# A change to a kernel

A Trainium2 kernel in Tile for eight cores. Each change is traced through the code before it is run; then its result is given, and at the end why.

## The inputs

From the reference program:

~~~python
kernel_name = 'mk_decoder_preln_d1_seqx_r4_ea51df'
~~~

The reference program's inputs, by name, type and shape, before any split over the cores:

~~~text
x: bfloat16 [4, 1024, 256]
ctx_1024: bfloat16 [4, 64, 256]
L0_attn_W_qkv: bfloat16 [256, 768]
L0_attn_b_qkv: bfloat16 [768]
L0_attn_W_out: bfloat16 [256, 256]
L0_attn_b_out: bfloat16 [256]
L0_xattn_Wq: bfloat16 [256, 256]
L0_xattn_bq: bfloat16 [256]
L0_xattn_Wk: bfloat16 [256, 256]
L0_xattn_bk: bfloat16 [256]
L0_xattn_Wv: bfloat16 [256, 256]
L0_xattn_bv: bfloat16 [256]
L0_xattn_Wo: bfloat16 [256, 256]
L0_xattn_bo: bfloat16 [256]
L0_ffn_W_fc: bfloat16 [1024, 256]
L0_ffn_ln_w: bfloat16 [1024]
L0_ffn_ln_b: bfloat16 [1024]
L0_ffn_W_proj: bfloat16 [256, 1024]
~~~

## The kernel

This version passes the check below.

~~~python
import numpy as np
import concourse.bass as bass
from concourse import mybir
F32 = mybir.dt.float32
BF16 = mybir.dt.bfloat16
ACTF = mybir.ActivationFunctionType
ALU = mybir.AluOpType
AXX = mybir.AxisListType.X
P = 128
E = 256
H = 16
D = 16
HID = 1024
LN_EPS = 1e-5
ALL8 = ("core_a", "core_b", "hbm")
def input_shard_spec():
    return {
        "x": (("core_a", "core_b"), "hbm", None),
        "ctx_1024": (("core_a", "core_b"), None, None),
        "L0_ffn_W_fc": (ALL8, None),
        "L0_ffn_W_proj": (None, ALL8),
        "L0_ffn_ln_w": (ALL8,),
        "L0_ffn_ln_b": (ALL8,),
    }
def peer(arm, src_rank, dst_rank):
    from concourse.libnrt import PhysicalAddress, get_dma_mask_from_physical, logical_to_physical_core_id
    base = arm.logical - arm.logical % 8
    src = logical_to_physical_core_id(base + src_rank, arm.node_id_4)
    dst = logical_to_physical_core_id(base + dst_rank, arm.node_id_4)
    pa = PhysicalAddress.from_phys(dst, node_id=arm.node_id_4)
    return pa.pnc, pa.rid, get_dma_mask_from_physical(src, dst)
def kernel(tc, ins, outs):
    from contextlib import ExitStack
    with ExitStack() as st:
        build(tc, ins, outs[0], st)
def build(tc, ins, out, st):
    nc = tc.nc
    V, A, T, G = nc.vector, nc.scalar, nc.tensor, nc.gpsimd
    cpool = st.enter_context(tc.tile_pool(name="const", bufs=1))
    wpool = st.enter_context(tc.tile_pool(name="work", bufs=2))
    ppool = st.enter_context(tc.tile_pool(name="probs", bufs=8))
    psS = st.enter_context(tc.tile_pool(name="psS", bufs=2, space=bass.MemoryType.PSUM))
    psO = st.enter_context(tc.tile_pool(name="psO", bufs=1, space=bass.MemoryType.PSUM))
    psM = st.enter_context(tc.tile_pool(name="psM", bufs=2, space=bass.MemoryType.PSUM))
    def misc(shape, dt=F32):
        return psM.tile(shape, dt, name="misc")
    def bigp(shape):
        return psS.tile(shape, F32, name="S")
    def const(shape, dt, name):
        return cpool.tile(shape, dt, name=name)
    A.preload_act_table_set("natural_log_exp_and_others")
    xv = ins["x"][0].rearrange("(p t) d -> p t d", t=4)
    xt = [const([P, n, E], BF16, f"xt{i}") for i, n in enumerate((1, 1, 2))]
    xs = [xt[0][:, 0, :], xt[1][:, 0, :], xt[2][:, 0, :], xt[2][:, 1, :]]
    hm = np.zeros((P, 140), np.float32)
    hm[:, :128] = np.eye(P)
    for p in range(P):
        hm[p, 128 + p // 16] = 1.0
        hm[p, 136 + p // 16 % 4] = 1.0
    import ml_dtypes
    cst_d = nc.inline_tensor(hm.astype(ml_dtypes.bfloat16), name="cst_d")
    cst = const([P, 140], BF16, "cst")
    ident = cst[:, 0:128]
    wq = ins["L0_attn_W_qkv"][:, :].rearrange("(k p) n -> p k n", p=P)
    wqkv = [const([P, 2, E], BF16, f"wqkv{i}") for i in range(3)]
    borow = const([1, E], BF16, "borow")
    nc.sync.dma_start(out=xt[0][:], in_=xv[:, 0:1, :])
    A.dma_start(out=wqkv[0][:], in_=wq[:, :, 0:256])
    nc.sync.dma_start(out=cst[:], in_=cst_d[:, :])
    bqc = const([P, 2], BF16, "bqc")
    A.dma_start(out=bqc[:], in_=ins["L0_attn_b_qkv"][0:256].rearrange("(c p) -> p c", p=P))
    nc.sync.dma_start(out=xt[1][:], in_=xv[:, 1:2, :])
    A.dma_start(out=wqkv[1][:], in_=wq[:, :, 256:512])
    nc.sync.dma_start(out=xt[2][:], in_=xv[:, 2:4, :])
    nc.sync.dma_start(out=wqkv[2][:], in_=wq[:, :, 512:768])
    epsc = const([P, 1], F32, "epsc")
    V.memset(epsc[:], LN_EPS)
    mhalf = const([P, 2], F32, "mhalf")
    ones_b = const([P, P], BF16, "ones_b")
    V.memset(ones_b[:], 1.0)
    ones_f = const([P, P], F32, "ones_f")
    scr = const([P, 512], BF16, "scr")
    V.memset(scr[:], 0.0)
    b2row = const([P, E], BF16, "b2row")
    bqf = const([P, 2], F32, "bqf")
    KV = [const([P, 2, 528], BF16, f"KV{g}") for g in range(4)]
    def Kap(t, c):
        return KV[t // 2][:, t % 2, c * P:(c + 1) * P]
    def Vap(t):
        return KV[t // 2][:, t % 2, 256:528].rearrange("p (h e) -> p h e", e=17)
    mask4 = const([P, 4, P], BF16, "mask4")
    mask8 = const([P, 8, P], BF16, "mask8")
    xnT = [const([P, 2, P], BF16, f"xnT{u}") for u in range(4)]
    Qm = [const([P, 2, 4, P], BF16, f"Qm{u}") for u in range(4)]
    QT = [const([P, 2, P], BF16, f"QT{u}") for u in range(4)]
    def rstd_pool(var, n, rs=None):
        if rs is None:
            rs = wpool.tile([P, n], F32, name="ln_rs")
        G.tensor_tensor(rs[:], var, mhalf[:, :n], ALU.pow)
        return rs
    def stats(t, mv):
        bs = wpool.tile([P, 6], F32, name="u_bs")
        V.bn_stats(bs[:], xs[t])
        V.bn_aggr(mv, bs[:])
    def rstd_act(mv, n):
        lg = wpool.tile([P, n], F32, name="u_lg")
        A.activation(lg[:], mv, ACTF.Ln, bias=epsc[:])
        rs = wpool.tile([P, n], F32, name="u_rs")
        A.activation(rs[:], lg[:], ACTF.Exp, scale=-0.5)
        return rs
    def unit_norm(t, mean, rs):
        xn = wpool.tile([P, E], BF16, name="u_xn")
        V.tensor_scalar(xn[:], xs[t], mean, rs, ALU.subtract, ALU.mult)
        return xn
    def unit_T(t, xn):
        tp = misc([P, 2, P], BF16)
        for k in range(2):
            T.transpose(tp[:, k, :], xn[:, k * P:(k + 1) * P], ident)
        V.tensor_copy(xnT[t][:], tp[:])
    def unit_q(t, q):
        for c in range(2):
            for k in range(2):
                T.matmul(q[:, c * P:(c + 1) * P], lhsT=wqkv[0][:, k, c * P:(c + 1) * P], rhs=xnT[t][:, k, :],
                         start=(k == 0), stop=(k == 1))
    def unit_k(t, kk):
        for c in range(2):
            for k in range(2):
                T.matmul(kk[:, c * P:(c + 1) * P], lhsT=wqkv[1][:, k, c * P:(c + 1) * P], rhs=xnT[t][:, k, :],
                         start=(k == 0), stop=(k == 1))
    def unit_v(t):
        v = misc([P, E])
        for k in range(2):
            T.matmul(v[:], lhsT=xnT[t][:, k, :], rhs=wqkv[2][:, k, :], start=(k == 0), stop=(k == 1))
        V.tensor_copy(Vap(t)[:, :, 0:16], v[:].rearrange("p (h d) -> p h d", d=16))
    def qmask(u, c):
        V.tensor_tensor(Qm[u][:, c], QT[u][:, c, :].unsqueeze(1).to_broadcast([P, 4, P]), mask4[:], ALU.mult)
    def load_w(name):
        t = const([P, 2, E], BF16, "w_" + name)
        nc.sync.dma_start(out=t[:], in_=ins[name][:, :].rearrange("(k p) n -> p k n", p=P))
        return t
    fcs = const([P, E], BF16, "fcs")
    nc.sync.dma_start(out=fcs[:], in_=ins["L0_ffn_W_fc"][:, :])
    pjs = const([P, 2, P], BF16, "pjs")
    nc.sync.dma_start(out=pjs[:], in_=ins["L0_ffn_W_proj"][:, :].rearrange("(k p) h -> p k h", p=P))
    wout = load_w("L0_attn_W_out")
    ctxt = const([64, E], BF16, "ctxt")
    nc.sync.dma_start(out=ctxt[:], in_=ins["ctx_1024"][0])
    wk2 = load_w("L0_xattn_Wk")
    wq2 = load_w("L0_xattn_Wq")
    wv2 = load_w("L0_xattn_Wv")
    wo2 = load_w("L0_xattn_Wo")
    cols = const([P, 6], BF16, "cols")
    lnwb = const([P, 2], BF16, "lnwb")
    G.dma_start(out=cols[:, 0:2], in_=ins["L0_attn_b_qkv"][512:768].rearrange("(c p) -> p c", p=P))
    boutb = const([P, E], BF16, "boutb")
    G.dma_start(out=boutb[:], in_=ins["L0_attn_b_out"][:].unsqueeze(0).to_broadcast([P, E]))
    G.dma_start(out=lnwb[:, 0:1], in_=ins["L0_ffn_ln_w"][:].unsqueeze(1))
    G.dma_start(out=lnwb[:, 1:2], in_=ins["L0_ffn_ln_b"][:].unsqueeze(1))
    def late_loads():
        G.dma_start(out=cols[:, 2:4], in_=ins["L0_xattn_bv"][:].rearrange("(c p) -> p c", p=P))
        G.dma_start(out=cols[:, 4:6], in_=ins["L0_xattn_bq"][:].rearrange("(c p) -> p c", p=P))
        G.dma_start(out=borow[:], in_=ins["L0_xattn_bo"][:].unsqueeze(0))
    W = {}
    def transpose_w(src, name):
        dst = const([P, 2, E], BF16, name)
        tp = misc([P, 2, E], BF16)
        for o in range(2):
            for k in range(2):
                T.transpose(tp[:, k, o * P:(o + 1) * P], src[:, o, k * P:(k + 1) * P], ident)
        V.tensor_copy(dst[:], tp[:])
        return dst
    def prep_x():
        lr = const([P, 2, P], BF16, "lr")
        sc = const([P, 2], F32, "bsc")
        V.tensor_scalar(sc[:], cols[:, 0:2], 1.0 / 16.0, None, ALU.mult)
        for k in range(2):
            V.tensor_scalar(lr[:, k, :], ones_b[:], sc[:, k:k + 1], None, ALU.mult)
        yield 0, .5, 2
        bp = misc([P, E])
        for k in range(2):
            T.matmul(bp[:], lhsT=lr[:, k, :], rhs=wout[:, k, :], start=(k == 0), stop=(k == 1))
        b1 = const([P, E], F32, "b1")
        V.tensor_tensor(b1[:], bp[:], boutb[:], ALU.add)
        W["b1"] = b1
        yield .26, .33, 1
        ctxT = const([P, 2, 2, 64], BF16, "ctxT")
        ctp = misc([P, 2, 64], BF16)
        for k in range(2):
            T.transpose(ctp[:, k, :], ctxt[:, k * P:(k + 1) * P], cst[0:64, 0:64])
        V.tensor_copy(ctxT[:], ctp[:].unsqueeze(2).to_broadcast([P, 2, 2, 64]))
        yield .25, .2, 1
        wkT = transpose_w(wk2, "wkT")
        yield .26, .33, 1
        K2m = const([P, 2, 8, 64], BF16, "K2m")
        k2 = misc([P, 2, 64])
        for c in range(2):
            for k in range(2):
                T.matmul(k2[:, c, :], lhsT=wkT[:, k, c * P:(c + 1) * P], rhs=ctxT[:, k, 0, :],
                         start=(k == 0), stop=(k == 1))
        k2s = const([P, 2, 64], BF16, "k2s")
        V.tensor_copy(k2s[:], k2[:])
        yield .16, .15, 1
        for c in range(2):
            V.tensor_tensor(K2m[:, c], k2s[:, c, :].unsqueeze(1).to_broadcast([P, 8, 64]),
                            mask8[:, :, 0:64], ALU.mult)
            yield 0, .34, 1
        W["wqT"] = transpose_w(wq2, "wqT")
        W["bq2"] = const([P, 2], F32, "bq2f")
        V.tensor_copy(W["bq2"][:], cols[:, 4:6])
        W["K2m"] = K2m
        yield .26, .4, 1
        wvT = transpose_w(wv2, "wvT")
        yield .26, .33, 1
        v2 = misc([P, E])
        for k in range(2):
            T.matmul(v2[:], lhsT=ctxT[:, k, :, :], rhs=wvT[:, k, :], start=(k == 0), stop=(k == 1))
        v2v = v2[:].rearrange("p (pr two d) -> p pr two d", two=2, d=16)
        for i in range(2):
            hs = slice(64 * i, 64 * i + 64)
            V.tensor_copy(V2x[hs, :, i, 0:16], v2v[hs, :, i, :])
        W["V2ok"] = 1
        yield .26, .4, 1
        W["woT"] = transpose_w(wo2, "woT")
        yield .26, .33, 1
        bp = misc([1, E])
        for k in range(2):
            T.matmul(bp[:], lhsT=cols[:, 2 + k:3 + k], rhs=W["woT"][:, k, :], start=(k == 0), stop=(k == 1))
        V.tensor_tensor(b2row[0:1, :], bp[:], borow[:], ALU.add)
        W["b2"] = b2row
        yield .35, .33, 1
    V2x = const([P, 8, 2, 17], BF16, "V2x")
    xb = const([P, 4, E], BF16, "xb")
    asum = const([P, 2], F32, "asum")
    gall = const([P, 8, 2], F32, "gall")
    wsh = const([P, 770], BF16, "wsh")
    wts = const([P, 8, 770], BF16, "wts")
    lnwf = const([P, 2], F32, "lnwf")
    def prep_pool():
        G.memset(V2x[:], 0.0)
        for i in range(2):
            G.memset(V2x[64 * i:64 * i + 64, :, i, 16:17], 1.0)
        G.memset(wsh[:, 512:513], 1.0)
        G.memset(wsh[:, 513:514], -1.0)
        G.tensor_copy(lnwf[:], lnwb[:])
        yield 0, 0, 1
        while "b1" not in W:
            yield 0, 0, 1
        for t in range(4):
            G.tensor_tensor(xb[:, t, :], xs[t], W["b1"][:], ALU.add)
            yield 0, 0, 1
        W["xb"] = 1
    def prep_f(cc):
        V.tensor_reduce(asum[:, 0:1], fcs[:], AXX, ALU.add, apply_absolute_value=True)
        V.tensor_reduce(asum[:, 1:2], pjs[:].rearrange("p a b -> p (a b)"), AXX, ALU.add, apply_absolute_value=True)
        cc.remote_dma_broadcast_einops(gall[:].rearrange("p r w -> p r w"), asum[:], remote_sem=cc.sems[2],
                                       repeat="R p f -> S p R f")
        cc.wait_inc(cc.sems[2], 16, acquire=[gall[:]])
        yield 0, .7, 14
        gsum = const([P, 2], F32, "gsum")
        V.tensor_reduce(gsum[:], gall[:].rearrange("p r w -> p w r"), AXX, ALU.add)
        yield 0, .1, 1
        gm = misc([P, 2])
        T.matmul(gm[:], lhsT=ones_f[:], rhs=gsum[:], start=True, stop=True)
        thr = const([P, 2, 2], F32, "thr")
        V.tensor_scalar(thr[:, :, 0], gm[:], 1.0 / (HID * E), 1e-6, ALU.mult, ALU.add)
        V.tensor_scalar(thr[:, :, 1], thr[:, :, 0], -0.5, None, ALU.mult)
        V.tensor_scalar(thr[:, :, 0], thr[:, :, 0], 0.5, None, ALU.mult)
        yield .1, .4, 1
        tern = []
        for wi, w in enumerate((fcs[:], pjs[:].rearrange("p a b -> p (a b)"))):
            ta = const([P, E], BF16, f"ta{wi}")
            tb = const([P, E], BF16, f"tb{wi}")
            V.tensor_scalar(ta[:], w, thr[:, wi, 1:2], 1.0, ALU.is_ge, ALU.subtract)
            V.tensor_scalar(tb[:], w, thr[:, wi, 0:1], None, ALU.is_gt)
            V.tensor_tensor(tb[:], tb[:], ta[:], ALU.add)
            tern.append(tb)
            yield 0, .6, 2
        tp = misc([P, 2, 2, P], BF16)
        for wi in range(2):
            for k in range(2):
                T.transpose(tp[:, wi, k, :], tern[wi][:, k * P:(k + 1) * P], ident)
        V.tensor_copy(wsh[:, 0:256], tp[:, 0])
        wp0 = const([P, E], BF16, "wp0")
        V.tensor_copy(wp0[:], tp[:, 1])
        yield .26, .4, 1
        G.tensor_scalar(wsh[:, 256:512], wp0[:], lnwf[:, 0:1], None, ALU.mult)
        G.tensor_scalar(wsh[:, 514:770], wp0[:], lnwf[:, 1:2], None, ALU.mult)
        cc.remote_dma_broadcast_einops(wts[:], wsh[:], remote_sem=cc.sems[3], repeat="R p f -> S p R f")
        cc.wait_inc(cc.sems[3], 16, acquire=[wts[:]])
        yield 0, 0, 9
        wsum = const([P, 4, 512], F32, "wsum")
        for t in range(4):
            for k, o in ((0, 256), (1, 514)):
                G.tensor_tensor(wsum[:, t, k * E:(k + 1) * E], wts[:, 2 * t, o:o + 256], wts[:, 2 * t + 1, o:o + 256],
                                ALU.add)
                yield 0, 0, 1
        for a, c in ((0, 1), (2, 3), (0, 2)):
            for k in range(2):
                ks = slice(k * E, (k + 1) * E)
                G.tensor_tensor(wsum[:, a, ks], wsum[:, a, ks], wsum[:, c, ks], ALU.add)
                yield 0, 0, 1
        W["wsum"] = wsum
        yield 0, 0, 1
        for k in range(2):
            col_sum(k)
            yield .5, .35, 2
        for b in range(2):
            add_c0(b)
            yield 0, 0, 1
    def col_sum(k):
        for nm in ("c0", "cs")[k:k + 1]:
            cs = misc([P, E])
            T.matmul(cs[:], lhsT=ones_f[:], rhs=W["wsum"][:, 0, (1 - k) * E:(2 - k) * E], start=True, stop=True)
            W[nm] = const([P, E], F32, nm + "f")
            V.tensor_copy(W[nm][:], cs[:])
    rall = const([P, 8, H], F32, "rall")
    cnt = const([P, 2], F32, "cnt")
    def normalise(O, idx=None):
        Ov = O[:, 0:272].rearrange("p (h e) -> p h e", e=17)
        if idx is None:
            r = wpool.tile([P, H], F32, name="rl")[:]
        else:
            r = rall[:, idx, :]
        V.reciprocal(r, Ov[:, :, 16])
        ao = wpool.tile([P, E], BF16, name="ao")
        V.tensor_tensor(ao[:].rearrange("p (h d) -> p h d", d=16), Ov[:, :, 0:16],
                        r.unsqueeze(2).to_broadcast([P, H, D]), ALU.mult)
        return ao
    def o_sum(b):
        o = wpool.tile([P, 272], F32, name="osum")
        V.tensor_copy(o[:], Ob[b][1][:, 0:272])
        yield
        V.tensor_tensor(o[:], o[:], Ob[b][0][:, 0:272], ALU.add)
        yield o
    def count_safe(j, idxs):
        n = len(idxs) * H
        r = rall[:, idxs[0]:idxs[-1] + 1, :].rearrange("p a h -> p (a h)")
        ok = wpool.tile([P, n], F32, name=f"ok{j}")
        V.tensor_scalar(ok[:], r, 1e-22, None, ALU.is_ge)
        ok2 = wpool.tile([P, n], F32, name=f"okb{j}")
        V.scalar_tensor_tensor(ok2[:], r, 1e22, ok[:], ALU.is_le, ALU.mult, accum_out=cnt[:, j:j + 1])
    def safe_count(cm, j):
        T.matmul(cm, lhsT=ones_f[:], rhs=cnt[:, j:j + 1], start=(j == 0), stop=(j == 1), skip_group_check=True)
        if j == 1:
            V.tensor_scalar(flag[:], cm[0:1, :], P * 8 * H - 0.5, None, ALU.is_gt)
    flag = const([1, 1], mybir.dt.int32, "flag")
    def safe_transpose(p):
        tp = misc([P, 8, P], BF16)
        for i in range(8):
            T.transpose(tp[:, i, :], p[:, i * P:(i + 1) * P], ident)
        pT = wpool.tile([P, 8, P], BF16, name="pT")
        V.tensor_copy(pT[:], tp[:])
        return pT
    def recompute():
        ds = bass.ds
        qall = const([P, 8, P], BF16, "qall")
        qw = const([P, 16, P], BF16, "qw")
        osb = const([P, 16, 17], F32, "osb")
        xall = const([P, 4, E], F32, "xall")
        gall2 = const([P, 4, 8 * P], BF16, "gall2")
        xcall = const([P, 4, E], F32, "xcall")
        yall = const([P, 4, E], BF16, "yall")
        for u in range(4):
            V.tensor_copy(qall[:, 2 * u:2 * u + 2, :], QT[u][:])
        with tc.For_i(0, 4) as b:
            for c in range(2):
                for g in range(2):
                    V.tensor_tensor(qw[:, c * 8 + g * 4:c * 8 + g * 4 + 4, :],
                                    qall[:, ds(b * 2 + c, 1), :].to_broadcast([P, 4, P]),
                                    mask8[:, g * 4:g * 4 + 4, :], ALU.mult)
            with tc.For_i(0, 16) as h:
                S = bigp([P, 8 * P])
                for kb in range(8):
                    T.matmul(S[:, kb * P:(kb + 1) * P], lhsT=qw[:, ds(h, 1), :].rearrange("p a q -> p (a q)"),
                             rhs=KV[kb // 2][:, kb % 2, ds((h // 8) * P, P)], start=True, stop=True)
                m = wpool.tile([P, 1], F32, name="rmax")
                V.tensor_reduce(m[:], S[:], AXX, ALU.max)
                V.tensor_scalar(m[:], m[:], -1.0, None, ALU.mult)
                p = wpool.tile([P, 8 * P], BF16, name="psafe")
                A.activation(p[:], S[:], ACTF.Exp, bias=m[:])
                pT = safe_transpose(p)
                o = misc([P, 17])
                for kb in range(8):
                    T.matmul(o[:], lhsT=pT[:, kb, :], rhs=KV[kb // 2][:, kb % 2, ds(h * 17 + 256, 17)],
                             start=(kb == 0), stop=(kb == 7))
                V.tensor_copy(osb[:, ds(h, 1), :].rearrange("p a e -> p (a e)"), o[:])
            aoT = transpose_act(normalise(osb[:].rearrange("p h e -> p (h e)")), "aoT", False)
            X = misc([P, E])
            T.matmul(X[:], lhsT=ident, rhs=xb[:, ds(b, 1), :].rearrange("p a e -> p (a e)"), start=True, stop=False,
                     skip_group_check=True)
            for k in range(2):
                T.matmul(X[:], lhsT=aoT[:, k, :], rhs=wout[:, k, :], start=False, stop=(k == 1), skip_group_check=True)
            mv, rs = ln_stats(X[:])
            q2T = x_q(transpose_act(ln_norm(X[:], mv, rs), "xn2T", False))
            S = bigp([P, 2, 512])
            for c in range(2):
                T.matmul(S[:, c, :], lhsT=q2T[:, c, :], rhs=W["K2m"][:, c].rearrange("p h m -> p (h m)"),
                         start=True, stop=True)
            Sv = S[:].rearrange("p c (h m) -> p (c h) m", m=64)
            m = wpool.tile([P, H], F32, name="xmax")
            V.tensor_reduce(m[:], Sv, AXX, ALU.max)
            sh = wpool.tile([P, H, 64], F32, name="xshift")
            V.tensor_tensor(sh[:], Sv, m[:].unsqueeze(2).to_broadcast([P, H, 64]), ALU.subtract)
            p = wpool.tile([P, 8 * P], BF16, name="psafe")
            A.activation(p[:], sh[:].rearrange("p h m -> p (h m)"), ACTF.Exp, scale=0.25)
            pT = safe_transpose(p)
            O2 = misc([P, 512])
            for pr in range(8):
                T.matmul(O2[:, pr * 34:(pr + 1) * 34], lhsT=pT[:, pr, :], rhs=V2x[:, pr, :, :],
                         start=(pr == 0), stop=True, skip_group_check=True)
            x_proj(X, transpose_act(normalise(O2), "ao2T", False))
            xv = xall[:, ds(b, 1), :].rearrange("p a e -> p (a e)")
            V.tensor_copy(xv, X[:])
            mv, rs = ln_stats(xv)
            xT = transpose_act(ln_norm(xv, mv, rs), "xn3s", False)
            xc = xcall[:, ds(b, 1), :].rearrange("p a e -> p (a e)")
            V.tensor_tensor(xc, xv, W["c0"][:], ALU.add)
            S = bigp([P, 8, P])
            for t in range(8):
                for k in range(2):
                    T.matmul(S[:, t, :], lhsT=wts[:, t, k * P:(k + 1) * P], rhs=xT[:, k, :],
                             start=(k == 0), stop=(k == 1))
            gs = wpool.tile([P, 8, P], BF16, name="gs")
            A.activation(gs[:].rearrange("p t q -> p (t q)"), S[:].rearrange("p t q -> p (t q)"), ACTF.Gelu)
            V.tensor_copy(gall2[:, ds(b, 1), :].rearrange("p a e -> p (a e)"), gs[:].rearrange("p t q -> p (t q)"))
            Gt["safe"] = gs
            y_stat("safe")
            y_main("safe")
            sm, rs = y_rs("safe")
            V.scalar_tensor_tensor(yall[:, ds(b, 1), :].rearrange("p a e -> p (a e)"), y_mid("safe", sm)[:], rs[:], xc,
                                   ALU.mult, ALU.add)
        for i in range(3):
            V.tensor_copy(Gt[i][:].rearrange("p t q -> p (t q)"), gall2[:, i, :])
            V.tensor_copy(x2c[i][:], xcall[:, i, :])
        V.tensor_copy(yout[0][:], yall[:, 0, :])
        return xall[:, 3, :]
    def evac(dst, src, tail):
        if tail:
            A.activation(dst, src, ACTF.Copy)
        else:
            V.tensor_copy(dst, src)
    def transpose_pe(src):
        tp = misc([P, 2, P], BF16)
        for k in range(2):
            T.transpose(tp[:, k, :], src[:, k * P:(k + 1) * P], ident)
        return tp
    def transpose_act(src, name, tail):
        tp = misc([P, 2, P], BF16)
        for k in range(2):
            T.transpose(tp[:, k, :], src[:, k * P:(k + 1) * P], ident)
        dst = wpool.tile([P, 2, P], BF16, name=name)
        evac(dst[:], tp[:], tail)
        return dst
    ln_n = [0]
    bs9 = [const([P, 9], F32, f"bs9_{i}") for i in range(2)]
    def ln_stats(src, mv=None, rs=None):
        bs = bs9[ln_n[0] % 2]
        ln_n[0] += 1
        if mv is None:
            mv = wpool.tile([P, 2], F32, name="c_mv")
        V.bn_stats(bs[:, 0:6], src)
        V.bn_aggr(mv[:], bs[:])
        return mv, rstd_pool(mv[:, 1:2], 1, rs)
    def ln_norm(src, mv, rs):
        xn = wpool.tile([P, E], BF16, name="c_xn")
        V.tensor_scalar(xn[:], src, mv[:, 0:1], rs[:], ALU.subtract, ALU.mult)
        return xn
    xn3T = [const([P, 2, P], BF16, f"xn3T{b}") for b in range(4)]
    x2c = [const([P, E], F32, f"x2c{b}") for b in range(4)]
    yout = [const([P, E], BF16, f"yout{b}") for b in range(4)]
    def chain(b):
        ao = normalise([*o_sum(b)][1], b)
        yield 0, 2.0, 1
        aoT = transpose_act(ao, "aoT", False)
        yield .13, .2, 1
        while "xb" not in W:
            yield 0, 0, 1
        pr = misc([P, E])
        for k in range(2):
            T.matmul(pr[:], lhsT=aoT[:, k, :], rhs=wout[:, k, :], start=(k == 0), stop=(k == 1))
        V.tensor_tensor(x2c[b][:], pr[:], xb[:, b, :], ALU.add)
        mv, rs = ln_stats(x2c[b][:])
        yield .26, .85, 2
        xn = ln_norm(x2c[b][:], mv, rs)
        yield 0, .45, 2 if b < 2 else 1
        xn2T = transpose_act(xn, "xn2T", False)
        yield .13, .2, 1
        while "K2m" not in W:
            yield 0, 0, 1
        q2T = x_q(xn2T)
        yield .26, .4, 1
        for hf in range(2):
            x_S(b, hf, q2T)
            if hf or b < 2:
                yield .26, 0, 1
        pts = [x_exp(b, hf) for hf in range(2)]
        yield -.4, 0, 1
        while "V2ok" not in W:
            yield 0, 0, 1
        for hf in range(2):
            x_PV(b, hf, pts[hf])
        yield .2, 0, 1
        ao2 = normalise(W["O2", b], 4 + b)
        yield 0, .6, 1
        ao2T = transpose_act(ao2, "ao2T", False)
        yield .13, .2, 1
        while "b2" not in W:
            yield 0, 0, 1
        pr = misc([P, E])
        T.matmul(pr[:], lhsT=ones_b[:], rhs=W["b2"][:], start=True, stop=False)
        for k in range(2):
            T.matmul(pr[:], lhsT=ao2T[:, k, :], rhs=W["woT"][:, k, :], start=False, stop=(k == 1))
        V.tensor_tensor(x2c[b][:], pr[:], x2c[b][:], ALU.add)
        mv, rs = ln_stats(x2c[b][:])
        yield .4, .85, 2 if b < 2 else 1
        xn3 = ln_norm(x2c[b][:], mv, rs)
        yield 0, .45, 2 if b < 2 else 1
        tp = misc([P, 2, P], BF16)
        for k in range(2):
            T.transpose(tp[:, k, :], xn3[:, k * P:(k + 1) * P], ident)
        V.tensor_copy(xn3T[b][:], tp[:])
        yield .13, .2, 1
    def x_proj(X, ao2T):
        T.matmul(X[:], lhsT=ones_b[:], rhs=W["b2"][:], start=False, stop=False, skip_group_check=True)
        for k in range(2):
            T.matmul(X[:], lhsT=ao2T[:, k, :], rhs=W["woT"][:, k, :], start=False, stop=(k == 1),
                     skip_group_check=True)
    def add_c0(b):
        G.tensor_tensor(x2c[b][:], x2c[b][:], W["c0"][:], ALU.add)
    def tail_chain(rest, osum3):
        b = 3
        ao = normalise(next(osum3), b)
        gelu(0)
        hidden(1, range(0, 3))
        aoT = transpose_act(ao, "aoT", False)
        X = psO.tile([P, 512], F32, name="O0")[:, 0:E]
        T.matmul(X[:], lhsT=ident, rhs=xb[:, b, :], start=True, stop=False, skip_group_check=True)
        hidden(1, range(3, 5))
        for k in range(2):
            T.matmul(X[:], lhsT=aoT[:, k, :], rhs=wout[:, k, :], start=False, stop=(k == 1), skip_group_check=True)
        mv, rs = ln_stats(X[:])
        hidden(1, range(5, 8))
        rest(1)
        gelu(1)
        yM[0] = psO.tile([P, 512], F32, name="O1")[:]
        y_stat(0)
        sm0 = wpool.tile([P, 3], F32, name="sm")
        xn = ln_norm(X[:], mv, rs)
        var0 = y_var(0, sm0)
        y_stat(1)
        rs0 = rstd_pool(var0[:], 1)
        rest(1)
        y_main(0, range(0, 1))
        xn2T = transpose_act(xn, "xn2T", False)
        y_main(0, range(1, 4))
        var1 = y_var(1, sm1)
        q2T = x_q(xn2T)
        rest(99)
        add_c0(2)
        y_main(0, range(4, 8))
        Stile["x", b, 1] = bigp([P, 4, P])[:]
        x_S(b, 0, q2T)
        x_S(b, 1, q2T)
        pt0 = x_exp(b, 0)
        pt1 = x_exp(b, 1)
        rstd_pool(var1[:], 1, rs1)
        y_fin(0, y_mid(0, sm0), rs0)
        hidden(2, range(0, 5))
        x_PV(b, 0, pt0)
        hidden(2, range(5, 8))
        x_PV(b, 1, pt1)
        gelu(2)
        count_safe(0, range(0, 7))
        cm = misc([P, 256])
        y_main(1, range(0, 4))
        keep_warm(cm[:, 64:], 22, 48)
        safe_count(cm[:, 0:1], 0)
        ao2 = normalise(W["O2", b], 7)
        count_safe(1, [7])
        tp = transpose_pe(ao2)
        y_main(1, range(4, 8))
        ao2T = wpool.tile([P, 2, P], BF16, name="ao2T")
        V.tensor_copy(ao2T[:], tp[:])
        safe_count(cm[:, 0:1], 1)
        x_proj(X, ao2T)
        keep_warm(bigp([P, 512]), 2, 256)
        y_mid(1, sm1, tt1)
        y_main(2)
        ln_stats(X[:], mv3, rs3)
        safe = nc.values_load(flag[:], min_val=0, max_val=1)
        with tc.If(safe, preferred_fallthrough_block=False) as guard:
            pass
        with guard.Else():
            V.tensor_copy(X[:], recompute())
            ln_stats(X[:], mv3, rs3)
            y_stat(1)
            y_rs(1, sm1, rs1)
            yM[1] = bigp([P, 512])
            y_main(1)
            y_mid(1, sm1, tt1)
            y_main(2)
        y_stat(2)
        xn3 = ln_norm(X[:], mv3, rs3)
        tp = transpose_pe(xn3)
        V.tensor_copy(xn3T[b][:], tp[:])
        pieces = (range(0, 2), range(2, 5), range(5, 8))
        yS[3] = [misc([P, 2, P]), bigp([P, 8, P]), bigp([P, 8, P])]
        Gt[3] = const([P, 8, P], BF16, "G3")
        for S, ts in zip(yS[3], pieces):
            for t in ts:
                for k in range(2):
                    T.matmul(S[:, t - ts[0], :], lhsT=wts[:, t, k * P:(k + 1) * P], rhs=xn3T[3][:, k, :],
                             start=(k == 0), stop=(k == 1))
        for S, ts in zip(yS[3], pieces):
            A.activation(Gt[3][:, ts[0]:ts[-1] + 1, :], S[:, 0:len(ts), :], ACTF.Gelu)
        y_fin(1, tt1, rs1)
        send([0], 4)
        send([1], 5)
        sm2, rs2 = y_rs(2)
        tt2 = y_mid(2, sm2)
        V.tensor_tensor(x2c[b][:], X[:], W["c0"][:], ALU.add)
        y_fin(2, tt2, rs2)
        send([2], 6)
        y_stat(3, range(0, 2))
        y_main(3, range(0, 1))
        y_stat(3, range(2, 5))
        y_main(3, range(1, 2))
        y_stat(3, range(5, 8))
        y_main(3, range(2, 8))
        sm3, rs3b = y_rs(3)
        y_fin(3, y_mid(3, sm3), rs3b)
        send([3], 7)
    def x_q(xn2T):
        q2 = misc([P, 2, P])
        q2T = wpool.tile([P, 2, P], BF16, name="q2T")
        for c in range(2):
            for k in range(2):
                T.matmul(q2[:, c, :], lhsT=W["wqT"][:, k, c * P:(c + 1) * P], rhs=xn2T[:, k, :],
                         start=(k == 0), stop=(k == 1))
        V.tensor_tensor(q2T[:], q2[:], W["bq2"][:].unsqueeze(2).to_broadcast([P, 2, P]), ALU.add)
        return q2T
    def x_S(b, hf, q2T):
        if ("x", b, hf) not in Stile:
            Stile["x", b, hf] = misc([P, 4, P])[:]
        S = Stile["x", b, hf]
        for g in range(4):
            T.matmul(S[:, g, :], lhsT=W["K2m"][:, hf, 2 * g:2 * g + 2, :].rearrange("p h m -> p (h m)"),
                     rhs=q2T[:, hf, :], start=True, stop=True)
    def x_exp(b, hf):
        pt = wpool.tile([P, 4, P], BF16, name="pt2")
        A.activation(pt[:], Stile.pop(("x", b, hf)), ACTF.Exp, scale=0.25)
        return pt
    def x_PV(b, hf, pt):
        if hf == 0:
            W["O2t", b] = misc([P, 512])
        O2 = W["O2t", b]
        for j in range(4):
            pr = hf * 4 + j
            T.matmul(O2[:, pr * 34:(pr + 1) * 34], lhsT=pt[:, j, :], rhs=V2x[:, pr, :, :],
                     start=(pr == 0), stop=True, skip_group_check=True)
        if hf == 1:
            W["O2", b] = O2
    Gt, yS, yP, yM = {}, {}, {}, {}
    mv3, rs3, sm1, rs1, tt1 = (const([P, n], F32, nm) for n, nm in
                               ((2, "mv3"), (1, "rs3"), (3, "sm1"), (1, "rs1"), (E, "tt1")))
    def hidden(b, ts=range(8)):
        if (b, ts[0] // 4) not in yS:
            yS[b, ts[0] // 4] = S = bigp([P, 8, P])
            if len(ts) != 4:
                yS[b, 1] = S
        S = yS[b, ts[0] // 4]
        for t in ts:
            for k in range(2):
                T.matmul(S[:, t, :], lhsT=wts[:, t, k * P:(k + 1) * P], rhs=xn3T[b][:, k, :],
                         start=(k == 0), stop=(k == 1))
    def gelu(b):
        if b not in Gt:
            Gt[b] = const([P, 8, P], BF16, f"G{b}")
        g = Gt[b]
        for hf in range(2):
            hs = slice(hf * 4, hf * 4 + 4)
            A.activation(g[:, hs, :], yS[b, hf][:, hs, :], ACTF.Gelu)
    def y_stat(b, ts=range(8)):
        if ts[0] == 0:
            yP[b] = misc([P, 512])
        y = yP[b]
        g = Gt[b]
        for t in ts:
            T.matmul(y[:, 0:128], lhsT=g[:, t, :], rhs=g[:, t, :], start=(t == 0), stop=(t == 7),
                     skip_group_check=True)
            T.matmul(y[:, 128:130], lhsT=g[:, t, :], rhs=wts[:, t, 512:514], start=False, stop=(t == 7),
                     skip_group_check=True)
    def y_main(b, ts=range(8)):
        if b not in yM:
            yM[b] = bigp([P, 2, 512])[:, 0, :] if b == "safe" else psO.tile([P, 512], F32, name="O1")[:]
        g = Gt[b]
        for t in ts:
            T.matmul(yM[b][:, 0:256], lhsT=g[:, t, :], rhs=wts[:, t, 256:512], start=(t == 0), stop=(t == 7),
                     skip_group_check=True)
    def y_var(b, sm):
        y = yP[b]
        dg = wpool.tile([P, P], F32, name="dg")
        V.tensor_scalar(sm[:, 0:2], y[:, 128:130], 1.0 / HID, None, ALU.mult)
        V.scalar_tensor_tensor(dg[:], y[:, 0:128], 1.0 / HID, ident, ALU.mult, ALU.mult, accum_out=sm[:, 2:3])
        nm = wpool.tile([P, 1], F32, name="nm")
        V.tensor_scalar(nm[:], sm[:, 0:1], sm[:, 1:2], LN_EPS, ALU.mult, ALU.add)
        var = wpool.tile([P, 1], F32, name="var")
        V.tensor_tensor(var[:], nm[:], sm[:, 2:3], ALU.add)
        return var
    def y_rs(b, sm=None, rs=None):
        if sm is None:
            sm = wpool.tile([P, 3], F32, name="sm")
        return sm, rstd_pool(y_var(b, sm)[:], 1, rs)
    def y_mid(b, sm, tt=None):
        if tt is None:
            tt = wpool.tile([P, E], F32, name="tt")
        V.scalar_tensor_tensor(tt[:], W["cs"][:], sm[:, 1:2], yM[b][:, 0:256], ALU.mult, ALU.add)
        return tt
    def y_fin(b, tt, rs):
        V.scalar_tensor_tensor(yout[b][:], tt[:], rs[:], x2c[b][:], ALU.mult, ALU.add)
    every = [const([P, 7, E], BF16, f"every{b}") for b in range(4)]
    ov = out[:, :, :].flatten_outer_dims().rearrange("(r p t) d -> p r t d", r=8, t=4)
    def send(blocks, sem):
        cc = W["cc"]
        for arm in tc.SwitchCoreId([mybir.EngineType.Pool, mybir.EngineType.SP], n=128):
            r = arm.logical % 8
            if r == 0:
                for b in blocks:
                    nc.sync.dma_start(out=ov[:, 0, b, :], in_=yout[b][:])
                n = len(blocks) * sum(bin(peer(arm, s, 0)[2]).count("1") for s in range(1, 8))
                cc.wait_inc(cc.sems[sem], n, acquire=[every[b][:] for b in blocks])
                for b in blocks:
                    nc.sync.dma_start(out=ov[:, 1:8, b, :], in_=every[b][:])
            else:
                pid, rid, mask = peer(arm, r, 0)
                for b in blocks:
                    cc.remote_dma(every[b][:, r - 1, :], yout[b][:], remote_sem=cc.sems[sem],
                                  pid=pid, routing_id=rid, dma_engine_mask=mask)
    tiles = [(b, kb, c) for b in range(4) for kb in range(8) for c in range(2)]
    Stile = {}
    Ob = {}
    def emit_S(i, fill=0):
        b, kb, c = tiles[i]
        S = bigp([P, 2, 512])
        for g in range(2 if fill else 0):
            rows = slice(64 * g, 64 * g + 64)
            T.matmul(S[:, g, 0:fill], lhsT=Kap(kb, c)[rows], rhs=scr[rows, 0:fill], start=True, stop=True)
        for g in range(2):
            rows = slice(64 * g, 64 * g + 64)
            T.matmul(S[:, g, :], lhsT=Kap(kb, c)[rows], rhs=Qm[b][rows, c].rearrange("p h q -> p (h q)"),
                     start=True, stop=True)
        Stile[i] = S
    def emit_exp(i):
        pt = ppool.tile([P, 8, P], BF16, name="pt")
        A.activation(pt[:].rearrange("p h q -> p (h q)"), Stile.pop(i)[:].rearrange("p g n -> p (g n)"), ACTF.Exp)
        return pt
    def emit_PV(i, pt):
        b, kb, c = tiles[i]
        if b not in Ob:
            Ob[b] = [psO.tile([P, 512], F32, name=f"O{g}") for g in range(2)]
        first, last = i % 16 == 0, i % 16 >= 14
        for j in range(8):
            h = c * 8 + j
            for g in range(2 if i < 62 else 1):
                rows = slice(64 * g, 64 * g + 64) if i < 62 else slice(0, P)
                T.matmul(Ob[b][g][:, h * 17:h * 17 + 17], lhsT=pt[rows, j, :], rhs=Vap(kb)[rows, h, :],
                         start=(first and j == 0), stop=last, skip_group_check=True)
    class Lane:
        def __init__(self, gen, start=0, force=False, urgent=False):
            self.gen, self.ready, self.force, self.urgent, self.live = gen, start, force, urgent, True
        def step(self):
            try:
                c = next(self.gen)
                return c
            except StopIteration:
                self.live = False
                return None
    class Side:
        def __init__(self):
            self.lanes, self.pe, self.dve, self.spent = [], 0.5, 1.0, 0
        def pump(self, i):
            self.pe = min(self.pe + .4, .45)
            self.spent = 0
            self.dve = min(self.dve + 0.85, 1.0)
            for l in self.lanes:
                while l.live and l.ready <= i and (l.force or l.urgent and i >= 46 or (self.pe > 0 and self.dve > 0)):
                    c = l.step()
                    if c is not None:
                        self.pe -= c[0]
                        self.spent += max(c[0], 0)
                        self.dve -= c[1]
                        l.ready = i + c[2]
            self.lanes = [l for l in self.lanes if l.live]
        def drain(self, n):
            while self.lanes and n > 0:
                n -= 1
                self.lanes[0].step()
                self.lanes = [l for l in self.lanes if l.live]
    def qmasks(u):
        for c in range(2):
            qmask(u, c)
            yield 0, .34, 1
    def qpart(t):
        q = misc([P, E])
        unit_q(t, q)
        for c in range(2):
            V.tensor_scalar(QT[t][:, c, :], q[:, c * P:(c + 1) * P], bqf[:, c:c + 1], None, ALU.add)
    def kpart(t):
        kk = misc([P, E])
        unit_k(t, kk)
        V.tensor_copy(KV[t // 2][:, t % 2, 0:256], kk[:])
    def keep_warm(out, n, width):
        for _ in range(n):
            T.matmul(out[:, 0:width], lhsT=scr[:, 0:P], rhs=scr[:, 0:width], start=True, stop=True)
    def startup():
        wu = bigp([P, 2, 512])
        keep_warm(wu[:, 0, :], 74, 48)
        G.tensor_copy(mask4[:], cst[:, 136:140].unsqueeze(2).to_broadcast([P, 4, P]))
        for g in range(2):
            G.memset(KV[g][:, :, 256:528].rearrange("p s (h e) -> p s h e", e=17)[:, :, :, 16:17], 16.0)
        G.memset(mhalf[:], -0.5)
        G.memset(ones_f[:], 1.0)
        G.memset(b2row[:], 0.0)
        for bs in bs9:
            G.memset(bs[:], 0.0)
            G.memset(bs[:, 8:9], E * LN_EPS)
        G.tensor_copy(mask8[:], cst[:, 128:136].unsqueeze(2).to_broadcast([P, 8, P]))
        mv = const([P, 4, 2], F32, "mv")
        stats(0, mv[:, 0, :])
        rs0 = rstd_act(mv[:, 0, 1:2], 1)
        V.tensor_copy(bqf[:], bqc[:])
        xn0 = unit_norm(0, mv[:, 0, 0:1], rs0[:])
        stats(1, mv[:, 1, :])
        rs1 = rstd_act(mv[:, 1, 1:2], 1)
        unit_T(0, xn0)
        q = misc([P, E])
        unit_q(0, q)
        for c in range(2):
            A.activation(QT[0][:, c, :], q[:, c * P:(c + 1) * P], ACTF.Identity, bias=bqf[:, c:c + 1])
        kk = misc([P, E])
        unit_k(0, kk)
        stats(2, mv[:, 2, :])
        stats(3, mv[:, 3, :])
        A.activation(KV[0][:, 0, 0:256], kk[:], ACTF.Copy)
        rs = rstd_act(mv[:, 2:4, 1], 2)
        qmask(0, 0)
        keep_warm(wu[:, 1, :], 28, 48)
        xn1 = unit_norm(1, mv[:, 1, 0:1], rs1[:])
        emit_S(0)
        qmask(0, 1)
        unit_T(1, xn1)
        kk = misc([P, E])
        unit_k(1, kk)
        emit_S(1)
        xn2 = unit_norm(2, mv[:, 2, 0:1], rs[:, 0:1])
        V.tensor_copy(KV[0][:, 1, 0:256], kk[:])
        xn3 = unit_norm(3, mv[:, 3, 0:1], rs[:, 1:2])
        unit_T(2, xn2)
        return xn3
    def units(cc, xn3):
        unit_v(0)
        kpart(2)
        yield .52, .66, 1
        unit_T(3, xn3)
        unit_v(1)
        pair_send(cc, 0)
        yield .4, .5, 1
        kpart(3)
        yield .26, .33, 1
        unit_v(2)
        yield .26, .33, 1
        unit_v(3)
        pair_send(cc, 1)
        late_loads()
        yield .26, .33, 1
    def qlane(u):
        qpart(u)
        yield .26, .5, 1
        yield from qmasks(u)
    def pair_send(cc, g):
        for arm in tc.SwitchCoreId([ENG.Pool], n=128):
            r = arm.logical % 8
            pid, rid, mask = peer(arm, r, r ^ 1)
            cc.remote_dma(KV[2 + g][:].rearrange("p s n -> p (s n)"), KV[g][:].rearrange("p s n -> p (s n)"),
                          remote_sem=cc.sems[g], pid=pid, routing_id=rid, dma_engine_mask=mask)
            cc.wait_inc(cc.sems[g], bin(peer(arm, r ^ 1, r)[2]).count("1"), acquire=[KV[2 + g][:]])
    ENG = mybir.EngineType
    shared = [KV[2], KV[3], gall, wts] + every
    with tc.collective(replica_groups=[list(range(8))], shared_outs=[e[:] for e in shared], sems=8) as cc:
        with tc.manual_schedule(engines={ENG.PE, ENG.Activation, ENG.DVE, ENG.Pool}):
            side = Side()
            W["cc"] = cc
            un = Lane(units(cc, startup()), 0, True)
            pf = Lane(prep_f(cc), 9)
            side.lanes = [un, Lane(prep_pool(), 6, True), Lane(qlane(1), 5, True), Lane(qlane(2), 20),
                          Lane(qlane(3), 36), Lane(prep_x(), 6), pf]
            pvq = []
            def pv():
                i, pt = pvq.pop(0)
                emit_PV(i, pt)
                if i % 16 == 15 and i < 63:
                    l = Lane(chain(i // 16), i + (5 if i < 47 else 4), urgent=i == 47)
                    side.dve -= l.step()[1]
                    side.lanes.insert(len(side.lanes) - (1 if side.lanes and side.lanes[-1].gen is pf.gen else 0), l)
            for i in range(64):
                pvq.append((i, emit_exp(i)))
                if i + 2 < 64:
                    emit_S(i + 2, max(0, min(512, int(450 - 1800 * side.spent)) // 32 * 32))
                if i % 16 == 0 and i > 0:
                    pv()
                elif i % 16 >= 2 or i < 16 and i > 0:
                    for _ in range(2 if len(pvq) > 2 else 1):
                        pv()
                if i < 62:
                    side.pump(i)
                elif i == 62:
                    while len(pvq) > 1:
                        pv()
                    osum3 = o_sum(3)
                    next(osum3)
                    hidden(0, range(0, 2))
            while len(pvq) > 1:
                pv()
            hidden(0, range(2, 4))
            pv()
            hidden(0, range(4, 8))
            tail_chain(side.drain, osum3)
~~~

## The check

Each version is built for the chip and then run in the instruction-level simulator with its race detector on. The run must end, and the outputs must be finite and agree with the reference within bounds. A version can fail by a data race, a semaphore race, a deadlock, NaN or inf, wrong values, a read of memory that it has not written, or a refusal by the build. The simulator fills memory that was never written with NaN and refuses most reads of bytes that still belong to an earlier tile. Tile gives a tile its slot at its first write; tiles of one tag take their slots in the order in which the code first writes them, while other ready work may be reordered; a deadlock over slots is found when the kernel is built.

## Change 1, to the kernel above

~~~diff
--- before.py
+++ after.py
@@ -444,8 +444,8 @@
         for k in range(2):
             T.transpose(tp[:, k, :], src[:, k * P:(k + 1) * P], ident)
         return tp
-    def transpose_act(src, name, tail):
-        tp = misc([P, 2, P], BF16)
+    def transpose_act(src, name, tail, pool=None):
+        tp = pool.tile([P, 2, P], BF16, name="S") if pool else misc([P, 2, P], BF16)
         for k in range(2):
             T.transpose(tp[:, k, :], src[:, k * P:(k + 1) * P], ident)
         dst = wpool.tile([P, 2, P], BF16, name=name)
@@ -511,6 +511,8 @@
         for k in range(2):
             T.matmul(pr[:], lhsT=ao2T[:, k, :], rhs=W["woT"][:, k, :], start=False, stop=(k == 1))
         V.tensor_tensor(x2c[b][:], pr[:], x2c[b][:], ALU.add)
+        if b == 2:
+            yield 0, .4, 0
         mv, rs = ln_stats(x2c[b][:])
         yield .4, .85, 2 if b < 2 else 1
         xn3 = ln_norm(x2c[b][:], mv, rs)
@@ -533,60 +535,62 @@
         gelu(0)
         hidden(1, range(0, 3))
         aoT = transpose_act(ao, "aoT", False)
+        rest(1)
         X = psO.tile([P, 512], F32, name="O0")[:, 0:E]
         T.matmul(X[:], lhsT=ident, rhs=xb[:, b, :], start=True, stop=False, skip_group_check=True)
         hidden(1, range(3, 5))
         for k in range(2):
             T.matmul(X[:], lhsT=aoT[:, k, :], rhs=wout[:, k, :], start=False, stop=(k == 1), skip_group_check=True)
         mv, rs = ln_stats(X[:])
+        rest(1)
         hidden(1, range(5, 8))
-        rest(1)
         gelu(1)
         yM[0] = psO.tile([P, 512], F32, name="O1")[:]
         y_stat(0)
         sm0 = wpool.tile([P, 3], F32, name="sm")
         xn = ln_norm(X[:], mv, rs)
+        y_stat(1)
+        rest(1)
+        xn2T = transpose_act(xn, "xn2T", False, psS)
+        y_main(0, range(0, 4))
         var0 = y_var(0, sm0)
-        y_stat(1)
         rs0 = rstd_pool(var0[:], 1)
-        rest(1)
-        y_main(0, range(0, 1))
-        xn2T = transpose_act(xn, "xn2T", False)
-        y_main(0, range(1, 4))
+        q2T = x_q(xn2T, bigp)
+        rest(99)
         var1 = y_var(1, sm1)
-        q2T = x_q(xn2T)
-        rest(99)
         add_c0(2)
         y_main(0, range(4, 8))
-        Stile["x", b, 1] = bigp([P, 4, P])[:]
+        for hf in range(2):
+            Stile["x", b, hf] = bigp([P, 4, P])[:]
         x_S(b, 0, q2T)
         x_S(b, 1, q2T)
         pt0 = x_exp(b, 0)
         pt1 = x_exp(b, 1)
         rstd_pool(var1[:], 1, rs1)
         y_fin(0, y_mid(0, sm0), rs0)
-        hidden(2, range(0, 5))
+        hidden(2, range(0, 4))
         x_PV(b, 0, pt0)
-        hidden(2, range(5, 8))
         x_PV(b, 1, pt1)
+        hidden(2, range(4, 8))
         gelu(2)
         count_safe(0, range(0, 7))
         cm = misc([P, 256])
         y_main(1, range(0, 4))
-        keep_warm(cm[:, 64:], 22, 48)
+        keep_warm(cm[:, 64:], 8, 48)
         safe_count(cm[:, 0:1], 0)
         ao2 = normalise(W["O2", b], 7)
         count_safe(1, [7])
         tp = transpose_pe(ao2)
-        y_main(1, range(4, 8))
         ao2T = wpool.tile([P, 2, P], BF16, name="ao2T")
         V.tensor_copy(ao2T[:], tp[:])
         safe_count(cm[:, 0:1], 1)
+        y_main(1, range(4, 7))
         x_proj(X, ao2T)
+        y_main(1, range(7, 8))
+        ln_stats(X[:], mv3, rs3)
         keep_warm(bigp([P, 512]), 2, 256)
         y_mid(1, sm1, tt1)
         y_main(2)
-        ln_stats(X[:], mv3, rs3)
         safe = nc.values_load(flag[:], min_val=0, max_val=1)
         with tc.If(safe, preferred_fallthrough_block=False) as guard:
             pass
@@ -630,8 +634,8 @@
         sm3, rs3b = y_rs(3)
         y_fin(3, y_mid(3, sm3), rs3b)
         send([3], 7)
-    def x_q(xn2T):
-        q2 = misc([P, 2, P])
+    def x_q(xn2T, alloc=misc):
+        q2 = alloc([P, 2, P])
         q2T = wpool.tile([P, 2, P], BF16, name="q2T")
         for c in range(2):
             for k in range(2):
@@ -664,10 +668,8 @@
     mv3, rs3, sm1, rs1, tt1 = (const([P, n], F32, nm) for n, nm in
                                ((2, "mv3"), (1, "rs3"), (3, "sm1"), (1, "rs1"), (E, "tt1")))
     def hidden(b, ts=range(8)):
-        if (b, ts[0] // 4) not in yS:
-            yS[b, ts[0] // 4] = S = bigp([P, 8, P])
-            if len(ts) != 4:
-                yS[b, 1] = S
+        if ts[0] == 0:
+            yS[b, 0] = yS[b, 1] = bigp([P, 8, P])
         S = yS[b, ts[0] // 4]
         for t in ts:
             for k in range(2):
~~~

### Trace

1. The diff, hunk by hunk.
 - `transpose_act` gains `pool`; with one given, `tp` is a BF16 tile named "S".
 - `chain` for b == 2 gets an extra `yield 0, .4, 0` between the `x2c` add and `ln_stats`.
 - `tail_chain`: a `rest(1)` after `aoT`, the second one before `hidden(1, range(5, 8))`, the third after `y_stat(1)`; `y_var(0)` moves behind `y_stat(1)`, `y_main(0, range(0, 4))` and the xn2T transpose; `x_q` takes `bigp`; `rest(99)` precedes `y_var(1)`; both `Stile["x", 3, hf]` become `bigp`; the splits of `hidden(2)` and `y_main(1)` change; warm matmuls 22 to 8; `ln_stats(X, mv3, rs3)` moves up.
 - `x_q` gets `alloc=misc`.
 - `hidden` allocates once, when `ts[0] == 0`, and sets both `yS` keys.

2. PSUM budget. "S" tiles are at most 4 KiB per partition, two banks, times two slots: 4 banks. O0 and O1 take 2, "misc" 2. The total is 8 banks. `pool.tile([P, 2, P], BF16, name="S")` needs 512 B and joins the existing tag, so nothing grows.

3. Which steps of chain(2) are left for the tail? This decides the misc question. PV 47 is emitted at loop 48 (queue [47, 48], one `pv()`), the first step runs there, and `ready` is 51. The lane is urgent, so from 51 on it is not held by budgets. Trips: 51 aoT, 52 projection (yield 2), 54 ln_norm, 55 xn2T, 56 `x_q`, 57 both `x_S`, 58 exps, 59 PVs, 60 normalise, 61 ao2T. `if i < 62` ends the pumping. Left are: (a) `pr` and the x2c add, (b) `ln_stats`, (c) `ln_norm`, (d) transpose to `xn3T[2]`. The loops on "xb", "K2m", "V2ok", "b2" cannot spin: `hidden(1, ...)` stands before every `rest` and needs `xn3T[1]`, so chain(1) has passed the same gates.

4. Which lane is `lanes[0]`? Chains are inserted ahead of `pf` when `pf` is last; the query lanes and chain(1) have delivered. So three `rest(1)` calls run (a), (b), (c), and `rest(99)` runs (d), then whatever remains of `pf`.

5. Could the misc tag deadlock, now that yP[0] and yP[1] are both open before `y_var(0)`? misc order: aoT's `tp`, freed by its DVE copy; `pr` of (a), freed by the x2c add; yP[0]; yP[1]. Between `y_stat(1)` and `var0 = y_var(0, sm0)` come step (c), which is `V.tensor_scalar` only, `transpose_act(xn, "xn2T", False, psS)`, and `y_main(0)` in O1. None asks for misc. Had the new yield been absent, step (d) would have run there and stuck behind yP[0]; `yield 0, .4, 0` puts `ln_norm` there instead.

6. Then `q2T = x_q(xn2T, bigp)` asks for S, and `rest(99)` asks for misc while yP[1] is still open. yP[0] was freed by `y_var(0)`, written earlier. (d) takes that slot and its `V.tensor_copy` frees it. If `pf` still owes `col_sum(0)` and `col_sum(1)`, they need misc too, each freed by its own copy. Does that need a strict two-slot rotation to be absent? `recompute` keeps X in misc through xn2T's `tp`, q2, O2 and ao2T's `tp`, so one slot is already reused while the other is held. No cycle: DVE's `y_var(1)` stands after these copies and none waits on it.

7. S tag, in first-write order: S62, S63, h0, h1, tp, q2, x0, x1, h2, warm. h0 follows exp 62; h1 follows exp 63; tp follows `gelu(0)`; q2 follows `gelu(1)`; x0 follows tp's evacuation; x1 follows the q2 add; h2 follows `pt0`; warm follows `pt1`. Every releaser is written before its taker. PE waits at `y_stat(1)` for `gelu(1)`, which needs `hidden(1, range(5, 8))`, earlier on PE. Later `yS[3]` takes two S tiles after `gelu(2)` and the warm matmuls. The chain of takers is acyclic.

8. `hidden` by hand. b=0: range(0,2) allocates; range(2,4) reads `yS[0, 0]`; range(4,8) reads `yS[0, 1]`, the same tile. b=1: 0-3 allocates; starts 3 and 5 map to keys 0 and 1. b=2: 0-4 allocates, 4-8 uses key 1. With the old rule a first range of length 4 would have made two tiles. `gelu` finds both halves written.

9. Accumulation bits. The Trainium skill's page on PSUM says `first_mm` clears a whole bank over the quadrants written. q2's two groups run one after the other, so a clear meets only finished data. `y_main(1)` in 0-4, 4-7, 7-8 accumulates in O1; `x_proj` writes O0; cm is in its own bank, and `safe_count` j=1 follows j=0 with no start in that bank between. Eight warm matmuls still precede j=0. O2's start occurs only at pr 0. No sum is cut.

10. Work pool, two slots each. `c_mv` and `ln_rs`: tail (X), then step (b), then rs0. X's pair is last read by `ln_norm(X...)`, before rs0. Step (c) also precedes rs0 now. rs0 lives to `y_fin(0)`; rs1 and rs3 are constants. `c_xn`: tail xn, then (c). `pt2`: two. `dg`, `nm`, `var`: two calls, and var1 survives to `rstd_pool(var1[:], 1, rs1)`. No third live tile appears.

11. Data order. `add_c0(2)` alters x2c[2]; (b) and (c) read it earlier. `W["c0"]` and `W["cs"]` are read only after `rest(99)`. `y_mid(0)` follows all of `y_main(0)`, and O1 is refilled by `y_main(1)` after it. The moved `ln_stats(X[:], mv3, rs3)` stands after the last `x_proj` matmul; the Else arm rewrites X, mv3 and rs3 itself. `y_mid(1, sm1, tt1)` still precedes `y_main(2)`, which takes O1 again. Tile supplies the waits on these tiles.

12. Operands. `T.transpose` writes BF16 to PSUM as in misc, at unit step and even length; DVE copies it out. The add of `bq2` reads one PSUM tensor input. No Pool instruction gains a PSUM operand. `misc` is bound before `def x_q`, so the default exists.

13. Weighing. No fault stands. The riskiest new access is the pair yP[0]/yP[1] filling misc before `y_var(0)`; the extra yield in chain(2), together with `psS` and `bigp` for the tail's tiles, closes it. The residual doubt is the builder's slot search in step 6. The forecast is that the version passes.

Verdict before the run: it passes the check (chance of passing: 85 in 100).

### Result

The version passed the check.

## Why change 1 passed

A near version deadlocked:

~~~text
concourse.bass_interp.DeadlockException: Deadlock detected!
Tile misc_2840 (needed by I-2841, InstMatmult from kernel.py::450) is waiting for a slot of tag 'misc' (without tag= or offset=, a tile's tag is its name) of pool 'psM' (bufs=2); all of that tag's slots are held by misc_2801, misc_2821.
If the tiles on a line above must be live at the same time, raise bufs= for their tag or give some of them another tag.
Core 0, ins I-2842, InstMatmult from kernel.py::450 deadlocked waiting for instruction I-2841, InstMatmult from kernel.py::450 to start in instruction I-2842
[cut]
~~~

From that version to this one:

~~~diff
--- before.py
+++ after.py
@@ -445,6 +445,6 @@
             T.transpose(tp[:, k, :], src[:, k * P:(k + 1) * P], ident)
         return tp
-    def transpose_act(src, name, tail):
-        tp = misc([P, 2, P], BF16)
+    def transpose_act(src, name, tail, pool=None):
+        tp = pool.tile([P, 2, P], BF16, name="S") if pool else misc([P, 2, P], BF16)
         for k in range(2):
             T.transpose(tp[:, k, :], src[:, k * P:(k + 1) * P], ident)
@@ -552,14 +552,15 @@
         y_stat(1)
         rest(1)
-        xn2T = transpose_act(xn, "xn2T", False)
+        xn2T = transpose_act(xn, "xn2T", False, psS)
         y_main(0, range(0, 4))
         var0 = y_var(0, sm0)
         rs0 = rstd_pool(var0[:], 1)
-        q2T = x_q(xn2T)
+        q2T = x_q(xn2T, bigp)
         rest(99)
         var1 = y_var(1, sm1)
         add_c0(2)
         y_main(0, range(4, 8))
-        Stile["x", b, 1] = bigp([P, 4, P])[:]
+        for hf in range(2):
+            Stile["x", b, hf] = bigp([P, 4, P])[:]
         x_S(b, 0, q2T)
         x_S(b, 1, q2T)
@@ -568,8 +569,8 @@
         rstd_pool(var1[:], 1, rs1)
         y_fin(0, y_mid(0, sm0), rs0)
-        hidden(2, range(0, 5))
+        hidden(2, range(0, 4))
         x_PV(b, 0, pt0)
-        hidden(2, range(5, 8))
         x_PV(b, 1, pt1)
+        hidden(2, range(4, 8))
         gelu(2)
         count_safe(0, range(0, 7))
@@ -634,6 +635,6 @@
         y_fin(3, y_mid(3, sm3), rs3b)
         send([3], 7)
-    def x_q(xn2T):
-        q2 = misc([P, 2, P])
+    def x_q(xn2T, alloc=misc):
+        q2 = alloc([P, 2, P])
         q2T = wpool.tile([P, 2, P], BF16, name="q2T")
         for c in range(2):
@@ -668,8 +669,6 @@
                                ((2, "mv3"), (1, "rs3"), (3, "sm1"), (1, "rs1"), (E, "tt1")))
     def hidden(b, ts=range(8)):
-        if (b, ts[0] // 4) not in yS:
-            yS[b, ts[0] // 4] = S = bigp([P, 8, P])
-            if len(ts) != 4:
-                yS[b, 1] = S
+        if ts[0] == 0:
+            yS[b, 0] = yS[b, 1] = bigp([P, 8, P])
         S = yS[b, ts[0] // 4]
         for t in ts:
~~~

The place most likely to break is the two-slot "misc" tag once `y_stat(0)` and `y_stat(1)` are both written before `var0 = y_var(0, sm0)`. From there until `y_var(0)`, `yP[0]` and `yP[1]` hold both slots.

The near version called `transpose_act(xn, "xn2T", False)` in that stretch, so its `tp` was a third misc tile. The manual schedule covers PE and DVE. On DVE the copy out of `tp` precedes the `y_var(0)` that would release `yP[0]`, so the transpose waits for a release that waits for the transpose.

The message fits. misc_2840 is needed by I-2841 at the matmult inside `transpose_act`, with I-2842 waiting behind it. The message gives no variable names, but every earlier misc tile has its last reader written before this point, so the holders misc_2801 and misc_2821 are `yP[0]` and `yP[1]`.

Here `transpose_act(xn, "xn2T", False, psS)` takes the tile from "S", where a slot is released by `gelu(0)`, written earlier. `yield 0, .4, 0` in chain(2), already in the near version, makes the third `rest(1)` run `ln_norm`, which needs no misc tile.

In the earlier kernel `y_var(0)` stood before `y_stat(1)`. The rule, that a tile waits for a free slot of its tag, comes from the message. No program came of the near version.

On a chip. No chip run of this version is shown, and a pass in the simulator leaves that open.

The trace in hindsight. The forecast was right. Step 5 decided it: between `y_stat(1)` and `y_var(0)` nothing asks for misc.

Step 13 credits too much with "together with `psS` and `bigp`". `x_q` and `x_S` come after `var0 = y_var(0, sm0)`, so a misc tile there could take the slot of `yP[0]`. Only the extra yield and `psS` close that stretch (`x_q` on misc with this order: not run).

Recounted and holding: eight PSUM banks; chain(2) trips 51 to 61 with four pieces left; the S order; 22 to 8 warm matmuls.

Step 11 is too wide in saying that `W["c0"]` is read only after `rest(99)`: `prep_f` itself calls `add_c0(b)` for b 0 and 1, at the latest inside `rest(99)`. This is harmless, since both calls follow `col_sum(0)`.

Step 4 asserts that the earlier lanes "have delivered" without counting them. The pass settles that doubt and the slot doubt of step 6 for the build and simulator.

To carry over. When a reader that releases a PSUM tile is moved later under a manual schedule, list every tile of that tag first written before the reader's new place, including those in generator steps run there, and compare the live count with `bufs`.
